# A change to a kernel

A Trainium2 kernel in Tile for eight cores. Each change is traced through the code before it is run; then its result is given, and at the end why.

## The inputs

From the reference program:

~~~python
kernel_name = 'mk_vit_tower_postln_d2_tok_img1024_r4_f86a9c'
~~~

The reference program's inputs, by name, type and shape, before any split over the cores:

~~~text
x: bfloat16 [32, 3, 96, 96]
L0_tok_W: bfloat16 [256, 768]
L0_tok_b: bfloat16 [256]
L0_tok_cls_token: bfloat16 [1, 1, 256]
L0_tok_pos_embedding: bfloat16 [1, 37, 256]
L0_attn_q_heads: bfloat16 [256, 256]
L0_attn_k_heads: bfloat16 [256, 256]
L0_attn_v_heads: bfloat16 [256, 256]
L0_attn_output_proj: bfloat16 [256, 256]
L0_ffn_Wr: bfloat16 [8, 256]
L0_ffn_We: bfloat16 [8, 256, 256]
L1_attn_w_q: bfloat16 [16, 64, 256]
L1_attn_w_k: bfloat16 [16, 64, 256]
L1_attn_w_v: bfloat16 [16, 64, 256]
L1_attn_w_o: bfloat16 [1024, 256]
L1_ffn_w_gate: bfloat16 [1024, 256]
L1_ffn_w_up: bfloat16 [1024, 256]
L1_ffn_w_down: bfloat16 [256, 1024]
~~~

## The kernel

This version passes the check below.

~~~python
import numpy as np
import ml_dtypes
from concourse import mybir
import concourse.bass as bass
BF = mybir.dt.bfloat16
F32 = mybir.dt.float32
F16 = mybir.dt.float16
ACT = mybir.ActivationFunctionType
ALU = mybir.AluOpType
AX = mybir.AxisListType.X
NEG = -1.0e30
T = 148
S = 37
def input_shard_spec():
    return {"x": (("core_a", "core_b", "hbm"), None, None, None)}
def _constants():
    c = np.zeros((128, 576), np.float32)
    c[:, 0:128] = np.eye(128)
    for i in range(2):
        c[0:S, 128 + 64 * i:128 + 64 * i + S] = np.eye(S)
    r = np.arange(S)
    for i in range(2):
        c[S, 128 + 64 * i + S:128 + 64 * i + 64] = 1.0
    c[S, 256:256 + S] = -1.0
    c[0:S, 256:256 + S] = np.where(r[None, :] <= r[:, None], 0.0, NEG)
    for b in range(4):
        c[0:S, 336 + S * b:336 + S * b + S] = np.eye(S)
        c[S, 336 + S * b] = 1.0
        c[S + 1, 336 + S * b + 1:336 + S * b + S] = 1.0
    t = np.arange(74)
    c[0:74, 488:488 + 74] = (t[:, None] < t[None, :]) & (t[:, None] // S == t[None, :] // S)
    return c.astype(ml_dtypes.bfloat16)
def _max_constants():
    c = np.zeros((128, 128 + S), np.float32)
    r = np.arange(S)
    spare = [64 * i + t for i in range(2) for t in range(S, 64)][:S]
    for i in range(2):
        c[64 * i:64 * i + S, 64 * i:64 * i + 64] = 1.0
        c[64 * i:64 * i + S, 128:128 + S] = np.eye(S)
        c[spare, 64 * i + r] = 1.0
    c[spare, 128:128 + S] = np.where(r[:, None] <= r[None, :], 0.0, NEG)
    return c.astype(ml_dtypes.bfloat16)
def kernel(tc, ins, outs):
    nc = tc.nc
    ins = {k: v[(slice(None),) * len(v.shape)] for k, v in ins.items()}
    out = outs[0][:, :, :].flatten_outer_dims()
    V, A, P, PE, SP = nc.vector, nc.scalar, nc.gpsimd, nc.tensor, nc.sync
    def bc(ap, shape):
        return ap.to_broadcast(shape)
    def view(ap, dims, off=0):
        return bass.AP(ap.tensor, ap.offset + off, [list(ap.ap[0])] + [list(d) for d in dims])
    ET = mybir.EngineType
    with tc.sbuf_pool(name="w", bufs=1) as wp, tc.sbuf_pool(name="a", bufs=1) as ap_, \
            tc.sbuf_pool(name="rot", bufs=2) as rp, tc.psum_pool(name="ps", bufs=1) as pp, \
            tc.manual_schedule(engines={ET.Pool, ET.PE, ET.DVE, ET.Activation}):
        def bk(i, dt=F32, name="bk"):
            return pp.tile([128, 512 if dt == F32 else 1024], dt, name=name, tag=f"b{i}")
        xn = wp.tile([72, 1536], BF, name="xn")
        SP.dma_start(out=xn[:], in_=ins["x"].rearrange("b c (h p) w -> (b c h) (p w)", p=16))
        cst = wp.tile([128, 576], BF, name="cst")
        A.dma_start(out=cst[:], in_=nc.inline_tensor(_constants(), name="kconst")[:, :])
        A.preload_act_table_set("natural_log_exp_and_others")
        def wT(name, key2d, rows, cols):
            t = wp.tile([128, cols // 128 * rows], BF, name=name)
            SP.dma_start_transpose(out=t[:].rearrange("p (a r) -> p a r", r=rows), in_=key2d)
            return t
        wtok = wT("wtok", ins["L0_tok_W"], 256, 768)
        add = wp.tile([39, 256], BF, name="add")
        A.dma_start(out=add[0:S, :], in_=ins["L0_tok_pos_embedding"][0, :, :])
        A.dma_start(out=add[S:S + 1, :], in_=ins["L0_tok_cls_token"][0, :, :])
        A.dma_start(out=add[S + 1:S + 2, :], in_=ins["L0_tok_b"].unsqueeze(0))
        wq0 = wT("wq0", ins["L0_attn_q_heads"], 256, 256)
        wk0 = wT("wk0", ins["L0_attn_k_heads"], 256, 256)
        cmx = wp.tile([128, 128 + S], BF, name="cmx")
        SP.dma_start(out=cmx[:], in_=nc.inline_tensor(_max_constants(), name="kmaxconst")[:, :])
        wv0 = wT("wv0", ins["L0_attn_v_heads"], 256, 256)
        wo0 = wT("wo0", ins["L0_attn_output_proj"], 256, 256)
        wr = wp.tile([8, 256], BF, name="wr")
        SP.dma_start(out=wr[:], in_=ins["L0_ffn_Wr"])
        ws = [wT("wg", ins["L1_ffn_w_gate"], 1024, 256), wT("wu", ins["L1_ffn_w_up"], 1024, 256)]
        we = wp.tile([128, 2, 8, 256], BF, name="we")
        for ic in range(2):
            SP.dma_start(out=we[:, ic], in_=ins["L0_ffn_We"][:, ic * 128:ic * 128 + 128, :].rearrange("e p f -> p e f"))
        wq1 = wT("wq1", ins["L1_attn_w_q"].rearrange("h d c -> (h d) c"), 1024, 256)
        wk1 = wT("wk1", ins["L1_attn_w_k"].rearrange("h d c -> (h d) c"), 1024, 256)
        ws.append(wT("wd", ins["L1_ffn_w_down"], 256, 1024))
        wv1 = wT("wv1", ins["L1_attn_w_v"].rearrange("h d c -> (h d) c"), 1024, 256)
        wo1 = wp.tile([128, 8, 256], BF, name="wo1")
        SP.dma_start(out=wo1[:], in_=ins["L1_attn_w_o"].rearrange("(a p) c -> p a c", p=128))
        ident = cst[:, 0:128]
        idp = cst[:, 128:256]
        maskq = cst[:, 256:256 + S]
        bones = cmx[:, 0:128]
        id2 = cmx[:, 128:128 + S]
        sel = cst[0:39, 336:336 + T]
        lt = cst[0:74, 488:562]
        pT = ap_.tile([128, 6, T], BF, name="pT")
        h0 = ap_.tile([128, 2, 4, 64], F16, name="h0")
        h2 = ap_.tile([128, 2, 4, 64], F16, name="h2")
        qT = ap_.tile([128, 4, 4, 64], F16, name="qT")
        kT = ap_.tile([128, 4, 4, 64], F16, name="kT")
        q1 = ap_.tile([128, 8, 4, 64], F16, name="q1")
        k1 = ap_.tile([128, 8, 4, 64], F16, name="k1")
        wq0p = wp.tile([128, 2, 16, 32], BF, name="wq0p")
        wk0p = wp.tile([128, 2, 16, 32], BF, name="wk0p")
        v0 = ap_.tile([128, 2, 16, 17], F16, name="v0")
        v1 = ap_.tile([128, 2, 16, 65], F16, name="v1")
        pt0 = ap_.tile([128, 32 * S + 32], F16, name="pt0")
        pt1 = ap_.tile([128, 2, 16 * S + 32], F16, name="pt1")
        eps = wp.tile([128, 1], F32, name="eps")
        id16 = wp.tile([128, 128], F16, name="id16")
        id32 = wp.tile([128, 128], F32, name="id32")
        ones32 = wp.tile([128, 128], F32, name="ones32")
        xr = wp.tile([72, 6, 16, 16], BF, name="xr")
        m1536 = wp.tile([128, 74], F16, name="m1536")
        id127 = wp.tile([128, 128], F32, name="id127")
        def pad(t):
            return t.rearrange("p a b t -> p (a b) t")[:, :, S:64]
        P.memset(wq0p[:].rearrange("p a h d -> p (a h) d")[:, :, 16:32], 0.0)
        P.memset(view(pT[:], [[T, 6], [S, 4]]), 0.0)
        P.memset(wk0p[:].rearrange("p a h d -> p (a h) d")[:, :, 16:32], 0.0)
        P.memset(pad(h0[:]), 0.0)
        P.memset(eps[:], 1e-5)
        P.tensor_copy(xr[:, 5], view(xn[:], [[96, 16], [1, 16]], 16 * 5))
        P.tensor_copy(id16[:], ident)
        P.memset(pad(qT[:]), 0.0)
        P.memset(pad(kT[:]), 0.0)
        P.memset(v0[:, :, :, 16:17], 1.0)
        P.memset(pt0[:, 32 * S:], 1.0)
        P.memset(pt1[:, :, 16 * S:], 1.0)
        P.memset(ones32[:], 1.0)
        P.tensor_copy(wk0p[:, :, :, 0:16].rearrange("p a h d -> p (a h) d"), wk0[:].rearrange("p (h d) -> p h d", d=16))
        P.memset(pad(h2[:]), 0.0)
        P.memset(v1[:, :, :, 64:65], 1.0)
        P.memset(pad(q1[:]), 0.0)
        P.memset(pad(k1[:]), 0.0)
        P.tensor_copy(id32[:], ident)
        P.memset(m1536[:], -1536.0)
        wz = wp.tile([128, 512], BF, name="wz")
        V.memset(wz[:], 0.0)
        def warm(b, n, cols=512):
            t = bk(b, name="warm")
            for _ in range(n):
                PE.matmul(t[:, 0:cols], wz[:, 0:128], wz[:, 0:cols], start=True, stop=True)
        warm(7, 6)
        V.tensor_copy(xr[:, 0:3], view(xn[:], [[16, 3], [96, 16], [1, 16]]))
        A.copy(xr[:, 3:5], view(xn[:], [[16, 2], [96, 16], [1, 16]], 48))
        pbs = []
        for half in range(2):
            pb = bk(half, BF, "pb")
            for wpi in range(6):
                PE.transpose(pb[:, wpi * 72:wpi * 72 + 72],
                             xr[:, wpi, half * 8:half * 8 + 8, :].rearrange("p a b -> p (a b)"), ident[0:72, 0:72])
            pbs.append(pb)
        def mask_mm(t, m, n8):
            PE.matmul(t[:, 0:n8 * S], idp, bc(m.unsqueeze(1), [128, n8, S]), start=True, stop=False)
        sb4 = [bk(4 + j, name="s0") for j in range(4)]
        for j in range(2):
            mask_mm(sb4[j], maskq, 8)
        for half in range(2):
            for c in range(3):
                src = view(pbs[half][:], [[18, 4], [1, 6], [72, 6]], c * 6)
                dst = view(pT[:], [[S, 4], [6, 6], [1, 6]], (c * 2 + half) * T + 1)
                if half == 0:
                    V.tensor_copy(dst, src)
                else:
                    A.copy(dst, src)
        V.tensor_copy(wq0p[:, :, :, 0:16].rearrange("p a h d -> p (a h) d"), wq0[:].rearrange("p (h d) -> p h d", d=16))
        hb_ = [bk(2 + ec, name="hps") for ec in range(2)]
        for ks in ((0, 2, 4), (1, 3, 5)):
            for ec in range(2):
                for k in ks:
                    PE.matmul(hb_[ec][:, 0:T], wtok[:, k * 256 + ec * 128:k * 256 + ec * 128 + 128], pT[:, k, :],
                              start=(k == 0), stop=False)
                if ks[0] == 1:
                    PE.matmul(hb_[ec][:, 0:T], add[:, ec * 128:ec * 128 + 128], sel, start=False, stop=True)
        V.tensor_copy(h0[:, 0, :, 0:S], hb_[0][:, 0:T].rearrange("p (b t) -> p b t", t=S))
        A.copy(h0[:, 1, :, 0:S], hb_[1][:, 0:T].rearrange("p (b t) -> p b t", t=S))
        z = [None, None]
        def ztok(p):
            z[p] = bk(0 if p == 0 else 6, name="z1")
            PE.matmul(z[p][0:74, 0:256], wz[:, 0:74], wz[:, 0:256], start=True, stop=False)
            for ic in range(2):
                PE.matmul(z[p][0:74, ic * 128:ic * 128 + 128], h0c[:, ic, p * 74:p * 74 + 74], id16[:], start=False, stop=False)
        for j in range(2, 4):
            mask_mm(sb4[j], maskq, 8)
        n = 0
        for gg in range(2):
            for w, dst in ((wq0p, qT), (wk0p, kT)):
                b_ = bk((1, 2, 3, 1)[n], name="qk")
                for g2 in range(2):
                    g = gg * 2 + g2
                    for ic in range(2):
                        PE.matmul(b_[:, g2 * T:g2 * T + T], w[:, ic, 4 * g:4 * g + 4, :].rearrange("p h d -> p (h d)"),
                                  h0[:, ic, :, 0:S], start=(ic == 0), stop=(ic == 1))
                d = dst[:, gg * 2:gg * 2 + 2, :, 0:S].rearrange("p a b t -> p (a b) t")
                sr = b_[:, 0:2 * T].rearrange("p (a t) -> p a t", t=S)
                if n % 2 == 0:
                    V.tensor_copy(d, sr)
                else:
                    A.copy(d, sr)
                n += 1
        negm = ap_.tile([128, 4, 8], BF, name="negm")
        a0 = ap_.tile([128, 2, 256], F16, name="a0")
        def heads0(banks, lw, rw, first, last):
            for p in range(2):
                for g in range(4):
                    for i in range(2):
                        for j in range(4):
                            PE.matmul(banks[j][64 * i:64 * i + 64, (p * 4 + g) * S:(p * 4 + g) * S + S],
                                      lw[32 * j:32 * j + 16, g, 2 * p + i, :], rw[32 * j:32 * j + 16, g, 2 * p + i, 0:S],
                                      start=(first and p == 0 and g == 0), stop=(last and p == 1 and g == 3))
        wsum = ap_.tile([128, 3, 4], F32, name="wsum")
        wabs = ap_.tile([128, 1024], BF, name="wabs")
        NS = (4, 4, 4)
        def abs_act(k, c):
            n = 2048 // NS[k]
            A.activation(wabs[:, 0:n], ws[k][:, c * n:c * n + n], ACT.Abs, accum_out=wsum[:, k, c:c + 1])
        dneg = ap_.tile([128, 4, 8, S], BF, name="dneg")
        def neg_max(nm, sb, dn, eng):
            V.tensor_reduce(out=nm, in_=sb[:, 0:8 * S].rearrange("p (h k) -> p h k", k=S),
                            axis=AX, op=ALU.max, negate=True)
            if eng is not None:
                diag(nm, dn, eng)
        def diag(nm, dn, eng):
            eng.tensor_tensor(out=dn, in0=bc(nm.unsqueeze(2), [128, 8, S]), in1=bc(id2.unsqueeze(1), [128, 8, S]),
                              op=ALU.mult)
        def values0(p, t):
            for ic in range(2):
                PE.matmul(t, h0[:, ic, 2 * p:2 * p + 2, :].rearrange("p a b -> p (a b)"),
                          wv0[:, ic * 256:ic * 256 + 256], start=(ic == 0), stop=(ic == 1))
        def v0_dst(p):
            return v0[:, p, :, 0:16]
        vb0 = bk(0, name="vb")
        values0(0, vb0[:, 0:256])
        A.copy(v0_dst(0), vb0[:, 0:256].rearrange("p (h d) -> p h d", d=16))
        h0c = ap_.tile([128, 2, T], F16, name="h0c")
        A.copy(h0c[:].rearrange("p a (b t) -> p (a b) t", t=S), h0[:].rearrange("p a b t -> p (a b) t")[:, :, 0:S])
        heads0(sb4, qT, kT, False, True)
        for j in range(4):
            neg_max(negm[:, j, :], sb4[j], dneg[:, j], P if j < 2 else None)
        for j in (2, 3):
            diag(negm[:, j, :], dneg[:, j], V)
        st4 = [bk(1 + j, name="st0") for j in range(4)]
        heads0(st4, kT, qT, True, False)
        def exp0(j):
            PE.matmul(st4[j][:, 0:8 * S], bones, dneg[:, j], start=False, stop=True)
            A.activation(pt0[:, j * 8 * S:(j + 1) * 8 * S], st4[j][:, 0:8 * S], ACT.Exp, scale=0.25)
        obs = [bk(7, name="o0"), None]
        def pv0(p, j):
            for g in range(4):
                h = 4 * g + j
                for i in range(2):
                    c0 = (j * 8 + p * 4 + g) * S
                    PE.matmul(obs[p][64 * i:64 * i + 64, h * 17:h * 17 + 17], pt0[64 * i:64 * i + S, c0:c0 + 64],
                              v0[64 * i:64 * i + S, p, h, :], start=True, stop=True)
        exp0(0)
        vb1 = bk(5, name="vb")
        values0(1, vb1[:, 0:256])
        V.tensor_copy(v0_dst(1), vb1[:, 0:256].rearrange("p (h d) -> p h d", d=16))
        ztok(0)
        for j in (2, 1, 3):
            exp0(j)
        pv0(0, 0)
        pv0(0, 2)
        pv0(0, 1)
        pv0(0, 3)
        abs_act(0, 0)
        abs_act(0, 1)
        rs0 = ap_.tile([128, 2, 16], F32, name="rs0")
        aT = ap_.tile([128, 2, T], F16, name="aT")
        obs[1] = bk(5, name="o0")
        for j in range(4):
            pv0(1, j)
        ztok(1)
        o3s = [obs[p][:, 0:272].rearrange("p (h d) -> p h d", d=17) for p in range(2)]
        for p in range(2):
            V.reciprocal(rs0[:, p, :], o3s[p][:, :, 16])
            V.tensor_tensor(out=a0[:, p, :].rearrange("p (h d) -> p h d", d=16), in0=o3s[p][:, :, 0:16],
                            in1=bc(rs0[:, p, :].unsqueeze(2), [128, 16, 16]), op=ALU.mult)
            tb = bk(2 + p, F16, "at")
            for ic in range(2):
                PE.transpose(tb[:, ic * 128:ic * 128 + 128], a0[:, p, ic * 128:ic * 128 + 128], id16[:])
            if p == 0:
                warm(4, 1)
            A.copy(view(aT[:], [[T, 2], [S, 2], [1, S]], p * 74), view(tb[:], [[128, 2], [64, 2], [1, S]]))
        wb_ = bk(1, BF, "wrb")
        for ic in range(2):
            PE.transpose(wb_[:, ic * 8:ic * 8 + 8], wr[:, ic * 128:ic * 128 + 128], ident[0:8, 0:8])
        abs_act(0, 2)
        for p in range(2):
            for ic in range(2):
                PE.matmul(z[p][0:74, 0:256], aT[:, ic, p * 74:p * 74 + 74], wo0[:, ic * 256:ic * 256 + 256],
                          start=False, stop=(ic == 1))
        ide5 = wp.tile([128, 128], F32, name="ide5")
        P.tensor_scalar(out=ide5[:], in0=ident, scalar1=1e-5, scalar2=0.0, op0=ALU.mult, op1=ALU.add)
        lneps = wp.tile([74, 1], F32, name="lneps")
        P.memset(lneps[:], float(np.log(1e-5)))
        P.tensor_scalar(out=id127[:], in0=ident, scalar1=127.0, scalar2=0.0, op0=ALU.mult, op1=ALU.add)
        wrT = ap_.tile([128, 2, 8], BF, name="wrT")
        V.tensor_copy(wrT[:].rearrange("p a e -> p (a e)"), wb_[:, 0:16])
        def ln_rstd(rs):
            A.activation(rs[:, 1:2], rs[:, 0:1], ACT.Exp, scale=-0.5)
        def ln_stats(zz, nm, fill=None, st6=None, rstd=True):
            mv = rp.tile([74, 2], F32, name=nm + "mv")
            rs = rp.tile([74, 2], F32, name=nm + "rs")
            if st6 is None:
                st6 = rp.tile([74, 6], F32, name=nm + "s")
                V.bn_stats(out=st6[:], in_=zz)
            if fill is not None:
                next(fill)
            V.bn_aggr(out=mv[:], in_=st6[:])
            A.activation(rs[:, 0:1], mv[:, 1:2], ACT.Ln, bias=eps[0:74, :])
            if rstd:
                ln_rstd(rs)
            return mv, rs
        def ln_apply(zz, dst, mr):
            V.tensor_scalar(out=dst, in0=zz, scalar1=mr[0][:, 0:1], scalar2=mr[1][:, 1:2],
                            op0=ALU.subtract, op1=ALU.mult)
        wmean = ap_.tile([128, 3], F32, name="wmean")
        winv = ap_.tile([128, 3], F32, name="winv")
        qw = [[wp.tile([128, 1024], BF, name=f"qw{k}{ic}") for ic in range(2)] for k in range(3)]
        def wmean_mm(k, b):
            mb = bk(b, name="wm")
            PE.matmul(mb[:, 0:NS[k]], ones32[:], wsum[:, k, 0:NS[k]], start=True, stop=True)
            return mb
        def wmean_of(k, mb):
            tot = rp.tile([128, 1], F32, name="wtot")
            V.tensor_reduce(out=tot[:], in_=mb[:, 0:NS[k]], axis=AX, op=ALU.add)
            yield
            V.tensor_scalar(out=wmean[:, k:k + 1], in0=tot[:], scalar1=1.0 / 262144.0, scalar2=1e-5,
                            op0=ALU.mult, op1=ALU.max)
            yield
            V.reciprocal(winv[:, k:k + 1], wmean[:, k:k + 1])
            yield
        def tern_a(k, ic, eng=P):
            eng.tensor_scalar(out=qw[k][ic][:], in0=ws[k][:, ic * 1024:ic * 1024 + 1024], scalar1=winv[:, k:k + 1],
                            scalar2=192.0, op0=ALU.mult, op1=ALU.add)
        def tern_b(k, ic):
            V.tensor_scalar(out=qw[k][ic][:], in0=qw[k][ic][:], scalar1=191.0, scalar2=193.0, op0=ALU.max, op1=ALU.min)
        def tern_c(k, ic):
            P.tensor_scalar(out=qw[k][ic][:], in0=qw[k][ic][:], scalar1=1.0, scalar2=-192.0, op0=ALU.mult, op1=ALU.add)
        h1b = ap_.tile([74, 2, 256], F16, name="h1b")
        h1T = ap_.tile([128, 2, T], F16, name="h1T")
        zz = [z[p][0:74, 0:256] for p in range(2)]
        ms = [ln_stats(zz[p], "ln1") for p in range(2)]
        for p in range(2):
            ln_apply(zz[p], h1b[:, p, :], ms[p])
        warm(2, 4)
        abs_act(0, 3)
        ye = [ap_.tile([74, 5, 256], F16, name=f"ye{p}") for p in range(2)]
        lbs, wks = [None, None], [None, None]
        ybs = {}
        def trans1(p):
            tb = bk(4 - p, F16, name="h1t")
            for ic in range(2):
                PE.transpose(tb[:, ic * 74:ic * 74 + 74], h1b[:, p, ic * 128:ic * 128 + 128], id16[0:74, 0:74])
            A.copy(h1T[:, :, p * 74:p * 74 + 74], tb[:, 0:148].rearrange("p (a t) -> p a t", a=2))
        def logits(p):
            lbs[p] = bk(7 if p == 0 else 5, name="lg")
            for ic in range(2):
                PE.matmul(lbs[p][0:74, 0:8], h1T[:, ic, p * 74:p * 74 + 74], wrT[:, ic, :], start=(ic == 0), stop=(ic == 1))
        def gate():
            G = [{}, {}]
            for p in range(2):
                G[p]["m8"] = rp.tile([74, 8], F32, name="m8")
                V.max(out=G[p]["m8"][:], in_=lbs[p][0:74, 0:8])
            for p in range(2):
                nv1 = rp.tile([74, 1], F32, name="nv1")
                V.tensor_scalar(out=nv1[:], in0=G[p]["m8"][:, 0:1], scalar1=-1.0, scalar2=None, op0=ALU.mult)
                mk = rp.tile([74, 8], BF, name="mk")
                V.tensor_scalar(out=mk[:], in0=lbs[p][0:74, 0:8], scalar1=G[p]["m8"][:, 1:2], scalar2=None, op0=ALU.is_ge)
                ex = rp.tile([74, 8], F32, name="ex")
                A.activation(ex[:], lbs[p][0:74, 0:8], ACT.Exp, bias=nv1[:])
                cm = bk(1 + p, name="cm")
                PE.matmul(cm[0:74, 0:8], lt, mk[:], start=True, stop=True)
                G[p].update(ex=ex, cm=cm)
            mb0 = G[1]["cm"][:, 16:20]
            PE.matmul(mb0, ones32[:], wsum[:, 0, :], start=True, stop=True)
            w0 = wmean_of(0, mb0)
            for p in range(2):
                we_ = rp.tile([74, 8], F32, name="we_")
                den = rp.tile([74, 1], F32, name="den")
                V.scalar_tensor_tensor(out=we_[:], in0=lbs[p][0:74, 0:8], scalar=G[p]["m8"][:, 1:2], in1=G[p]["ex"][:],
                                       op0=ALU.is_ge, op1=ALU.mult, accum_out=den[:])
                G[p].update(we=we_, den=den)
            next(w0)
            for p in range(2):
                rden = rp.tile([74, 1], F32, name="rden")
                V.reciprocal(rden[:], G[p]["den"][:])
                wk = rp.tile([74, 8], F32, name="wk")
                V.scalar_tensor_tensor(out=wk[:], in0=G[p]["cm"][0:74, 0:8], scalar=13.5, in1=G[p]["we"][:],
                                       op0=ALU.is_lt, op1=ALU.mult)
                G[p].update(rden=rden, wk=wk)
            next(w0)
            for p in range(2):
                wkn = rp.tile([74, 8], F32, name="wkn")
                V.tensor_scalar(out=wkn[:], in0=G[p]["wk"][:], scalar1=G[p]["rden"][:], scalar2=None, op0=ALU.mult)
                wks[p] = wkn
            next(w0)
            for ic in range(2):
                tern_a(0, ic)
        YB = (4, 3, 7, 5)
        def experts(p, t):
            yb = bk(YB[t], name="yb")
            for ic in range(2):
                PE.matmul(yb[0:74, :], h1T[:, ic, p * 74:p * 74 + 74],
                          we[:, ic, 2 * t:2 * t + 2, :].rearrange("p a f -> p (a f)"), start=(ic == 0), stop=(ic == 1))
            ybs[p, t] = yb
        def weigh_a(p, t):
            A.activation(ye[p][:, t, :], ybs[p, t][0:74, 0:256], ACT.Copy, scale=wks[p][:, 2 * t:2 * t + 1])
        def weigh_b(p, t, alone=False):
            w, y, src = wks[p][:, 2 * t + 1:2 * t + 2], ye[p][:, t, :], ybs[p, t][0:74, 256:512]
            if alone:
                V.tensor_scalar(out=ye[p][:, 4, :], in0=src, scalar1=w, scalar2=None, op0=ALU.mult)
            else:
                V.scalar_tensor_tensor(out=y, in0=src, scalar=w, in1=y, op0=ALU.mult, op1=ALU.add)
        z2 = [None, None]
        def comb(p, ts, last=True):
            for t in ts:
                PE.matmul(z2[p][0:74, 0:256], id16[0:74, 0:74], ye[p][:, t, :], start=False, stop=(t == ts[-1] and last))
        trans1(0)
        warm(2, 1)
        trans1(1)
        for p in range(2):
            z2[p] = bk(0 if p == 0 else 6, name="z2")
            PE.matmul(z2[p][0:74, 0:256], id16[0:74, 0:74], h1b[:, p, :], start=True, stop=False)
        logits(0)
        logits(1)
        abs_act(1, 0)
        experts(0, 0)
        gate()
        abs_act(1, 1)
        for t in range(1, 4):
            experts(0, t)
        weigh_b(0, 1, True)
        for t in (0, 2, 3, 1):
            weigh_a(0, t)
        for t in (0, 2, 3):
            weigh_b(0, t)
        YB = (1, 2, 4, 7)
        for t in range(4):
            experts(1, t)
        comb(0, (4, 0, 2, 1, 3))
        weigh_b(1, 0, True)
        for t in (1, 2, 3, 0):
            weigh_a(1, t)
        for t in (1, 2, 3):
            weigh_b(1, t)
        comb(1, (4, 1, 2, 0, 3))
        abs_act(1, 2)
        sb2 = [[bk(1 + 2 * p + r, name="s1") for r in range(2)] for p in range(2)]
        for p in range(2):
            for r in range(2):
                mask_mm(sb2[p][r], maskq, 8)
        h2b = ap_.tile([74, 2, 256], F16, name="h2b")
        zz = [z2[p][0:74, 0:256] for p in range(2)]
        ms = []
        for p in range(2):
            ms.append(ln_stats(zz[p], "ln2"))
        abs_act(1, 3)
        warm(5, 3)
        ln_apply(zz[0], h2b[:, 0, :], ms[0])
        ln_apply(zz[1], h2b[:, 1, :], ms[1])
        for ic in range(2):
            tern_b(0, ic)
            tern_c(0, ic)
        for p in range(2):
            if p == 1:
                warm(7, 1)
                mb1 = wmean_mm(1, 5)
            tb = bk(7 if p == 1 else 0, F16, "h2t")
            for ic in range(2):
                PE.transpose(tb[:, ic * 74:ic * 74 + 74], h2b[:, p, ic * 128:ic * 128 + 128], id16[0:74, 0:74])
            A.copy(h2[:, :, 2 * p:2 * p + 2, 0:S], tb[:, 0:148].rearrange("p (a i t) -> p a i t", a=2, i=2))
        for _ in wmean_of(1, mb1):
            pass
        for ic in range(2):
            tern_a(1, ic)
        warm(0, 1)
        abs_act(2, 0)
        abs_act(2, 1)
        n = 0
        for c0, cn in ((0, 3), (3, 3), (6, 2)):
            for w, dst in ((wq1, q1), (wk1, k1)):
                b_ = bk((0, 6, 5, 7, 0, 6)[n], name="qk1")
                for c in range(cn):
                    for ic in range(2):
                        PE.matmul(b_[:, c * T:c * T + T], w[:, ic * 1024 + (c0 + c) * 128:ic * 1024 + (c0 + c) * 128 + 128],
                                  h2[:, ic, :, 0:S], start=(ic == 0), stop=(ic == 1))
                d = dst[:, c0:c0 + cn, :, 0:S].rearrange("p a b t -> p (a b) t")
                sr = b_[:, 0:cn * T].rearrange("p (a t) -> p a t", t=S)
                if n % 2 == 0:
                    V.tensor_copy(d, sr)
                else:
                    A.copy(d, sr)
                n += 1
        dneg1 = ap_.tile([128, 2, 2, 8, S], BF, name="dneg1")
        negm1 = ap_.tile([128, 2, 2, 8], BF, name="negm1")
        a1 = ap_.tile([128, 2, 1024], F16, name="a1")
        rs1 = ap_.tile([128, 2, 16], F32, name="rs1")
        yT = ap_.tile([128, 8, T], F16, name="yT")
        def heads1(banks, p, lw, rw, first, last):
            for c in range(8):
                for i in range(2):
                    for r in range(2):
                        PE.matmul(banks[r][64 * i:64 * i + 64, c * S:c * S + S],
                                  lw[64 * r:64 * r + 64, c, 2 * p + i, :], rw[64 * r:64 * r + 64, c, 2 * p + i, 0:S],
                                  start=(first and c == 0), stop=(last and c == 7))
        def values(p, hh, b, eng):
            b_ = bk(b, name="v1b")
            for ic in range(2):
                PE.matmul(b_[:], h2[:, ic, 2 * p:2 * p + 2, :].rearrange("p a b -> p (a b)"),
                          wv1[:, ic * 1024 + hh * 512:ic * 1024 + hh * 512 + 512], start=(ic == 0), stop=(ic == 1))
            d, src = v1[:, p, hh * 8:hh * 8 + 8, 0:64], b_[:].rearrange("p (h d) -> p h d", d=64)
            if eng is V:
                V.tensor_copy(d, src)
            else:
                A.copy(d, src)
        st2 = [None, None]
        tern_b(1, 0)
        values(0, 0, 5, A)
        abs_act(2, 2)
        abs_act(2, 3)
        for p in range(2):
            heads1(sb2[p], p, q1, k1, False, True)
        neg_max(negm1[:, 0, 0, :], sb2[0][0], dneg1[:, 0, 0], P)
        neg_max(negm1[:, 0, 1, :], sb2[0][1], dneg1[:, 0, 1], None)
        neg_max(negm1[:, 1, 0, :], sb2[1][0], dneg1[:, 1, 0], P)
        diag(negm1[:, 0, 1, :], dneg1[:, 0, 1], V)
        neg_max(negm1[:, 1, 1, :], sb2[1][1], dneg1[:, 1, 1], None)
        diag(negm1[:, 1, 1, :], dneg1[:, 1, 1], V)
        tern_b(1, 1)
        for ic in range(2):
            tern_c(1, ic)
        for p in range(2):
            st2[p] = [bk(((0, 6), (5, 7))[p][r], name="st1") for r in range(2)]
            heads1(st2[p], p, k1, q1, True, False)
        def exps(p):
            for r in range(2):
                PE.matmul(st2[p][r][:, 0:8 * S], bones, dneg1[:, p, r], start=False, stop=True)
                A.activation(pt1[:, p, r * 8 * S:(r + 1) * 8 * S], st2[p][r][:, 0:8 * S], ACT.Exp, scale=0.125)
        values(0, 1, 1, A)
        exps(0)
        mb2 = wmean_mm(2, 2)
        for _ in wmean_of(2, mb2):
            pass
        for ic in range(2):
            tern_a(2, ic)
        values(1, 0, 3, V)
        exps(1)
        GR = ((0, 6), (6, 6), (12, 4))
        z3 = [None, None]
        obs = {}
        def pv(p, gi):
            h0_, hn = GR[gi]
            ob = bk(((0, 6, 2), (7, 1, 5))[p][gi], name="o1")
            for hh in range(hn):
                h = h0_ + hh
                for i in range(2):
                    c0 = ((h % 2) * 8 + h // 2) * S
                    PE.matmul(ob[64 * i:64 * i + 64, hh * 65:hh * 65 + 65], pt1[64 * i:64 * i + S, p, c0:c0 + 64],
                              v1[64 * i:64 * i + S, p, h, :], start=True, stop=True)
            obs[p, gi] = ob[:, 0:hn * 65].rearrange("p (h d) -> p h d", d=65)
        def rec(p, gi):
            h0_, hn = GR[gi]
            V.reciprocal(rs1[:, p, h0_:h0_ + hn], obs[p, gi][:, :, 64])
        def norm(p, gi):
            h0_, hn = GR[gi]
            V.tensor_tensor(out=a1[:, p, h0_ * 64:(h0_ + hn) * 64].rearrange("p (h d) -> p h d", d=64),
                            in0=obs[p, gi][:, :, 0:64],
                            in1=bc(rs1[:, p, h0_:h0_ + hn].unsqueeze(2), [128, hn, 64]), op=ALU.mult)
        yts = [None, None]
        def ytrans(p, gi, b=None, o=None):
            c0, cn = ((0, 3), (3, 3), (6, 2))[gi]
            if b is not None:
                yts[p] = bk(b, F16, "yt")
                o = 0
            else:
                o = c0
            for c in range(cn):
                PE.transpose(yts[p][:, (o + c) * 128:(o + c) * 128 + 128], a1[:, p, (c0 + c) * 128:(c0 + c) * 128 + 128], id16[:])
        def yevac(p, c0, cn, eng=None, o=0):
            (A.copy if eng is None else V.tensor_copy)(view(yT[:], [[T, cn], [S, 2], [1, S]], c0 * T + p * 74),
                                                       view(yts[p][:], [[128, cn], [64, 2], [1, S]], o * 128))
        def proj(p, cs, first=False, last=False):
            if first:
                z3[p] = bk(0 if p == 0 else 6, name="z3")
                PE.matmul(z3[p][0:74, 0:256], id16[0:74, 0:74], h2b[:, p, :], start=True, stop=False)
            for c in cs:
                PE.matmul(z3[p][0:74, 0:256], yT[:, c, p * 74:p * 74 + 74], wo1[:, c, :], start=False,
                          stop=(last and c == 5))
        def norm_act(p, gi, a=0, n=4):
            h0_, hn = GR[gi]
            for h in range(h0_ + a, h0_ + a + n):
                A.activation(a1[:, p, h * 64:h * 64 + 64], obs[p, gi][:, h - h0_, 0:64], ACT.Copy, scale=rs1[:, p, h:h + 1])
        values(1, 1, 4, A)
        for gi in (2, 0, 1):
            pv(0, gi)
        for gi in (2, 0, 1):
            pv(1, gi)
        rec(0, 2)
        norm_act(0, 2)
        rec(0, 0)
        rec(0, 1)
        norm(0, 0)
        rec(1, 2)
        norm(0, 1)
        ytrans(0, 2, 4)
        norm_act(1, 2, 0, 2)
        yevac(0, 6, 2)
        ytrans(0, 0, 3)
        ytrans(0, 1)
        norm_act(1, 2, 2, 2)
        yevac(0, 0, 3)
        yevac(0, 3, 3, o=3)
        proj(0, (6, 7), True)
        warm(2, 1)
        proj(0, (0, 1, 2))
        rec(1, 0)
        rec(1, 1)
        norm(1, 0)
        norm(1, 1)
        for ic in range(2):
            tern_b(2, ic)
            tern_c(2, ic)
        ytrans(1, 2, 4)
        yevac(1, 6, 2)
        ytrans(1, 0, 3, 0)
        yevac(1, 0, 3)
        proj(0, (3, 4, 5), last=True)
        ytrans(1, 1, 5, 0)
        yevac(1, 3, 3, V)
        proj(1, (6, 7, 0, 1, 2, 3, 4), True)
        proj(1, (5,), last=True)
        every = wp.tile([74, 2, 8, 256], BF, name="every")
        mine = wp.tile([74, 2, 256], BF, name="mine")
        dz = ap_.tile([74, 2, 256], F32, name="dz")
        h3 = ap_.tile([74, 2, 256], F32, name="h3")
        xqT = ap_.tile([128, 2, T], BF, name="xqT")
        c3s = ap_.tile([74, 2], F32, name="c3s")
        c3w = ap_.tile([74, 2], F32, name="c3w")
        wd127 = ap_.tile([128, 1], F32, name="wd127")
        P.tensor_scalar(out=wd127[:], in0=wmean[:, 2:3], scalar1=1.0 / 127.0, scalar2=0.0, op0=ALU.mult, op1=ALU.add)
        mg2u = ap_.tile([128, 1], F32, name="mg2u")
        P.tensor_tensor(out=mg2u[:], in0=wmean[:, 0:1], in1=wmean[:, 0:1], op=ALU.mult)
        P.tensor_tensor(out=mg2u[:], in0=mg2u[:], in1=wmean[:, 1:2], op=ALU.mult)
        dbs = [None, None]
        def offset(p):
            dbs[p] = bk((2, 5)[p], name="db")
            for c in range(8):
                PE.matmul(dbs[p][0:74, 0:256], m1536[:], qw[2][c // 4][:, c % 4 * 256:c % 4 * 256 + 256],
                          start=(c == 0), stop=False)
        st = [{}, {}]
        e3 = ap_.tile([74, 2], F32, name="e3")
        def V_bn(p):
            st6 = rp.tile([74, 6], F32, name="ln3s")
            V.bn_stats(out=st6[:], in_=z3[p][0:74, 0:256])
            return st6
        def q_a(p, st6=None, es=True, mid=None):
            mr = st[p]["mr"] = ln_stats(z3[p][0:74, 0:256], "ln3", st6=st6, rstd=False)
            if mid is not None:
                mid()
            q_es(p)
            if es:
                ln_rstd(mr[1])
        def q_es(p):
            mr = st[p]["mr"]
            es = st[p]["es"] = rp.tile([74, 1], F32, name="es")
            A.activation(es[:], mr[1][:, 0:1], ACT.Exp, scale=0.5, bias=lneps[:])
        def q_b(p):
            V.tensor_scalar(out=dz[:, p, :], in0=z3[p][0:74, 0:256], scalar1=st[p]["mr"][0][:, 0:1], scalar2=None,
                            op0=ALU.subtract)
        def q_c(p):
            am = rp.tile([74, 1], F32, name="am")
            V.tensor_reduce(out=am[:], in_=dz[:, p, :], axis=AX, op=ALU.max, apply_absolute_value=True)
            st[p]["am"] = am
        def q_d(p):
            rstd = st[p]["mr"][1][:, 1:2]
            ds = rp.tile([74, 1], F32, name="ds")
            V.tensor_scalar(out=ds[:], in0=st[p]["am"][:], scalar1=st[p]["es"][:], scalar2=1.0 / 127.0,
                            op0=ALU.max, op1=ALU.mult)
            st[p]["ds"] = ds
            isx = rp.tile([74, 1], F32, name="isx")
            P.tensor_tensor(out=isx[:], in0=ds[:], in1=rstd, op=ALU.mult)
            c3 = c3s[:, p:p + 1]
            P.tensor_tensor(out=c3, in0=isx[:], in1=isx[:], op=ALU.mult)
            P.tensor_tensor(out=c3, in0=c3, in1=isx[:], op=ALU.mult)
            P.tensor_tensor(out=c3, in0=c3, in1=mg2u[0:74, :], op=ALU.mult)
            P.tensor_tensor(out=c3w[:, p:p + 1], in0=c3, in1=wd127[0:74, :], op=ALU.mult)
            P.tensor_scalar(out=h3[:, p, :], in0=dz[:, p, :], scalar1=rstd, scalar2=0.0, op0=ALU.mult, op1=ALU.add)
        def q_e(p):
            sx = rp.tile([74, 1], F32, name="sx")
            V.reciprocal(sx[:], st[p]["ds"][:])
            st[p]["sx"] = sx
        def q_f(p):
            xq = rp.tile([74, 256], F16, name="xq")
            if p == 0:
                A.activation(xq[:], dz[:, p, :], ACT.Copy, scale=st[p]["sx"][:], bias=1536.0)
            else:
                V.tensor_scalar(out=xq[:], in0=dz[:, p, :], scalar1=st[p]["sx"][:], scalar2=1536.0, op0=ALU.mult, op1=ALU.add)
            tb = bk(3, F16, "xqt")
            for ic in range(2):
                PE.transpose(tb[:, ic * 74:ic * 74 + 74], xq[:, ic * 128:ic * 128 + 128], id16[0:74, 0:74])
            st[p]["tb"] = tb
        def q_g(p):
            src = st[p]["tb"][:, 0:148].rearrange("p (a t) -> p a t", a=2)
            if p == 0:
                A.activation(xqT[:, :, p * 74:p * 74 + 74], src, ACT.Copy, bias=-1536.0)
            else:
                V.tensor_scalar(out=xqT[:, :, p * 74:p * 74 + 74], in0=src, scalar1=-1536.0, scalar2=None, op0=ALU.add)
        hi = ap_.tile([128, 2, 8, 74], F32, name="hi")
        hm = ap_.tile([128, 2, 74], F32, name="hm")
        r2s, ubs = {}, {}
        def gu_mm(p, half, up):
            b_ = bk((((0, 1), (6, 0)), ((4, 7), (3, 4)))[up][p][half], name="ub" if up else "gb")
            for c in range(4):
                c_ = half * 4 + c
                for ic in range(2):
                    PE.matmul(b_[:, c * 74:c * 74 + 74], qw[up][ic][:, c_ * 128:c_ * 128 + 128],
                              xqT[:, ic, p * 74:p * 74 + 74], start=(ic == 0), stop=(ic == 1))
            if up:
                ubs[p, half] = b_
            else:
                r = r2s[p, half] = rp.tile([128, 296], F32, name=f"r{half}")
                A.activation(r[:], b_[:, 0:296], ACT.Relu)
        def square(p, half):
            r2 = rp.tile([128, 296], F32, name=f"q{half}")
            A.activation(r2[:], r2s[p, half][:], ACT.Square)
            r2s[p, half] = r2
        def hi_mul(p, half):
            V.tensor_tensor(out=hi[:, p, half * 4:half * 4 + 4, :].rearrange("p c t -> p (c t)"), in0=r2s[p, half][:],
                            in1=ubs[p, half][:, 0:296], op=ALU.mult)
        def hi_max(p):
            V.tensor_reduce(out=hm[:, p, :], in_=hi[:, p].rearrange("p c t -> p t c"), axis=AX, op=ALU.max,
                            apply_absolute_value=True)
        hq = ap_.tile([128, 2, 8, 74], F16, name="hq")
        hs = ap_.tile([128, 2, 8, 74], F32, name="hs")
        z4 = ap_.tile([74, 2, 256], F32, name="z4")
        hx = ap_.tile([74, 2], F32, name="hx")
        stp = ap_.tile([74, 2], F32, name="stp")
        hts, shs, bbs = [None, None], [None, None], [None, None]
        def hm_T(p):
            tb = hts[p] = bk((1, 6)[p], name="hmt")
            PE.matmul(tb[0:74, 128:129], ide5[0:74, 0:74], e3[:, p:p + 1], start=True, stop=True)
            PE.transpose(tb[0:74, 0:128], hm[:, p, :], id32[:])
        def h_scale(p):
            V.tensor_reduce(out=hx[:, p:p + 1], in_=hts[p][0:74, 0:129], axis=AX, op=ALU.max)
            sh = shs[p] = rp.tile([74, 1], F32, name="sh")
            V.reciprocal(sh[:], hx[:, p:p + 1])
            P.tensor_tensor(out=stp[:, p:p + 1], in0=hx[:, p:p + 1], in1=c3w[:, p:p + 1], op=ALU.mult)
        def h_bcast(p):
            bbs[p] = bk((7, 0)[p], name="shb")
            PE.matmul(bbs[p][:, 0:74], bc(shs[p][:], [74, 128]), id127[0:74, 0:74], start=True, stop=True)
        def h_quant(p, c0, cn, eng=V):
            b_ = bbs[p]
            if eng is P:
                b_ = rp.tile([128, 74], F32, name="shc")
                A.copy(b_[:], bbs2[:, 0:74])
            eng.tensor_tensor(out=hs[:, p, c0:c0 + cn, :], in0=hi[:, p, c0:c0 + cn, :],
                            in1=bc(b_[:, 0:74].unsqueeze(1), [128, cn, 74]), op=ALU.mult)
            if eng is V:
                hq_of(p, c0, cn)
        def hq_of(p, c0, cn):
            A.activation(hq[:, p, c0:c0 + cn, :], hs[:, p, c0:c0 + cn, :], ACT.Copy, bias=1536.0)
        def down(p, c0, cn):
            for c in range(c0, c0 + cn):
                PE.matmul(dbs[p][0:74, 0:256], hq[:, p, c, :], qw[2][c // 4][:, c % 4 * 256:c % 4 * 256 + 256],
                          start=False, stop=(c == 7))
        zz = [z4[:, p, :] for p in range(2)]
        def z4_of(p):
            V.scalar_tensor_tensor(out=zz[p], in0=dbs[p][0:74, 0:256], scalar=stp[:, p:p + 1], in1=h3[:, p, :],
                                   op0=ALU.mult, op1=ALU.add)
        q_a(0)
        q_b(0)
        q_c(0)
        offset(0)
        st6 = V_bn(1)
        q_d(0)
        q_a(1, st6, es=False, mid=lambda: (q_e(0), q_f(0)))
        q_b(1)
        q_g(0)
        ln_rstd(st[1]["mr"][1])
        for half in range(2):
            gu_mm(0, half, 0)
        q_c(1)
        q_d(1)
        q_e(1)
        q_f(1)
        for half in range(2):
            square(0, half)
        q_g(1)
        for half in range(2):
            gu_mm(0, half, 1)
        hi_mul(0, 0)
        V.reciprocal(e3[:], c3s[:])
        hi_mul(0, 1)
        for half in range(2):
            gu_mm(1, half, 0)
        for half in range(2):
            square(1, half)
            gu_mm(1, half, 1)
        hi_max(0)
        hi_mul(1, 0)
        offset(1)
        hm_T(0)
        hi_mul(1, 1)
        h_scale(0)
        warm(3, 2)
        hi_max(1)
        h_bcast(0)
        bbs2 = bk(1, name="shb2")
        PE.matmul(bbs2[:, 0:74], bc(shs[0][:], [74, 128]), id127[0:74, 0:74], start=True, stop=True)
        hm_T(1)
        warm(3, 2)
        h_quant(0, 4, 4, P)
        h_quant(0, 0, 4)
        hq_of(0, 4, 4)
        h_scale(1)
        h_bcast(1)
        down(0, 0, 8)
        for c0, cn in ((0, 2), (2, 3), (5, 3)):
            h_quant(1, c0, cn)
            down(1, c0, cn)
        z4_of(0)
        m0 = ln_stats(zz[0], "ln4")
        z4_of(1)
        m1 = ln_stats(zz[1], "ln4")
        ln_apply(zz[0], mine[:, 0, :], m0)
        ln_apply(zz[1], mine[:, 1, :], m1)
        ov = out.rearrange("(r p t) c -> p t r c", r=8, p=2)
        with tc.collective(replica_groups=[list(range(8))], shared_outs=[every[:]], sems=2) as cc:
            incs = [cc.remote_dma_broadcast_einops(every[:, p], mine[:, p], remote_sem=cc.sems[p],
                                                   repeat="R p f -> S p R f") for p in range(2)]
            for p in range(2):
                cc.wait_inc(cc.sems[p], incs[p], acquire=[every[:, p]])
                SP.dma_start(out=ov[p], in_=every[:, p])
~~~

## The check

Each version is built for the chip and then run in the instruction-level simulator with its race detector on. The run must end, and the outputs must be finite and agree with the reference within bounds. A version can fail by a data race, a semaphore race, a deadlock, NaN or inf, wrong values, a read of memory that it has not written, or a refusal by the build. The simulator fills memory that was never written with NaN and refuses most reads of bytes that still belong to an earlier tile. Tile gives a tile its slot at its first write; tiles of one tag take their slots in the order in which the code first writes them, while other ready work may be reordered; a deadlock over slots is found when the kernel is built.

## Change 1, to the kernel above

~~~diff
--- before.py
+++ after.py
@@ -242,7 +242,9 @@
         for j in (2, 3):
             diag(negm[:, j, :], dneg[:, j], V)
         st4 = [bk(1 + j, name="st0") for j in range(4)]
+        warm(0, 2)
         heads0(st4, kT, qT, True, False)
+        warm(0, 1)
         def exp0(j):
             PE.matmul(st4[j][:, 0:8 * S], bones, dneg[:, j], start=False, stop=True)
             A.activation(pt0[:, j * 8 * S:(j + 1) * 8 * S], st4[j][:, 0:8 * S], ACT.Exp, scale=0.25)
@@ -542,11 +544,7 @@
                 A.activation(pt1[:, p, r * 8 * S:(r + 1) * 8 * S], st2[p][r][:, 0:8 * S], ACT.Exp, scale=0.125)
         values(0, 1, 1, A)
         exps(0)
-        mb2 = wmean_mm(2, 2)
-        for _ in wmean_of(2, mb2):
-            pass
-        for ic in range(2):
-            tern_a(2, ic)
+        w2 = wmean_of(2, wmean_mm(2, 2))
         values(1, 0, 3, V)
         exps(1)
         GR = ((0, 6), (6, 6), (12, 4))
@@ -601,8 +599,13 @@
             pv(1, gi)
         rec(0, 2)
         norm_act(0, 2)
+        next(w2)
         rec(0, 0)
+        next(w2)
         rec(0, 1)
+        next(w2)
+        for ic in range(2):
+            tern_a(2, ic)
         norm(0, 0)
         rec(1, 2)
         norm(0, 1)
~~~

### Trace

1. Hunks in order.
   - Hunk 1 adds `warm(0, 2)` before `heads0(st4, kT, qT, True, False)` and `warm(0, 1)` after it. It touches tag `b0` (PSUM bank 0), `wz` and PE only.
   - Hunk 2 replaces `mb2 = wmean_mm(2, 2)`, its full drain and `tern_a(2, ic)` with `w2 = wmean_of(2, wmean_mm(2, 2))`. It touches tag `b2`, `wsum[:, 2]`, `wtot`, `wmean[:, 2]`, `winv[:, 2]` and `qw[2]`.
   - Hunk 3 places three `next(w2)` calls around `rec(0, 2)`, `rec(0, 0)` and `rec(0, 1)`, then `tern_a(2, ic)` on Pool.

2. Hunk 1, tag `b0`. The first writes before it are `pb` for half 0, then `vb0` by `values0(0, vb0[:, 0:256])`. The two new `warm` tiles follow, then `z[0]` in `ztok(0)`. The only reader of `vb0` is `A.copy(v0_dst(0), ...)`, traced ahead of `heads0(sb4, ...)`. Could PE wait on a later Activation instruction? No: that copy needs only PE's `values0(0)`, which is already behind it. The `warm` tiles have no reader, so each is released after its own matmuls.

3. Hunk 1, accumulation. `warm` writes `t[:, 0:512]` as fp32, 2048 bytes, exactly one bank, with `start=True`. The Trainium skill's PSUM page says such a matmul clears written-bits over its own bank and the quadrants it writes. The open `st4` groups are in banks 1 to 4, so their bits stay. `z[0]` later opens bank 0 with `start=True` over columns 0 to 255 and accumulates only there. Operands are `wz[:, 0:128]` and `wz[:, 0:512]`, memset on DVE before the first `warm(7, 6)`. This hunk closes clean.

4. Hunk 2, what runs when. `wmean_of` contains `yield`, so it is a generator and its body waits for `next`. Its argument is evaluated at the call, so `wmean_mm(2, 2)` runs at once: `bk(2, name="wm")` and a matmul into `mb[:, 0:4]`. The previous holder of `b2` is `sb2[0][1]`, whose reader `neg_max(negm1[:, 0, 1, :], ...)` is already traced. All four columns of `wsum[:, 2]` come from `abs_act(2, 0)` through `abs_act(2, 3)`, also already traced. The matmul itself is sound, but `mb` now holds bank 2 until `V.tensor_reduce(out=tot[:], in_=mb[:, 0:NS[k]], ...)`, which is the first `next(w2)`.

5. Does anything claim tag `b2` before that first `next`? `pv` picks `((0, 6, 2), (7, 1, 5))[p][gi]`. The loop `for gi in (2, 0, 1): pv(0, gi)` starts with gi = 2, so `pv(0, 2)` takes bank 2. Its middle trip, gi = 0, takes bank 0, and its last, gi = 1, takes bank 6. The p = 1 loop takes 5, 7 and 1. Thus `pv(0, 2)` is the next first write of tag `b2`, whose pool has `bufs=1`. It needs `mb` released, and the release depends on all accessors of `mb`, including the deferred reduce.

6. Can the reduce run while `pv(0, 2)` waits? DVE order from here is: the `values(1, 0, 3, V)` copy, then `rec(0, 2)`, then the first `next(w2)` with the reduce. `rec(0, 2)` is `V.reciprocal(rs1[:, 0, 12:16], obs[0, 2][:, :, 64])`, and `obs[0, 2]` is the bank 2 tile written by `pv(0, 2)`. The context opens `tc.manual_schedule(engines={ET.Pool, ET.PE, ET.DVE, ET.Activation})`, so DVE keeps the written order.

7. The cycle follows: the first write of `pv(0, 2)` on PE waits for the release of `mb`. That release waits for the reduce on DVE. The reduce is behind `rec(0, 2)` on DVE. `rec(0, 2)` reads what `pv(0, 2)` writes. Nothing outside the loop breaks it. In the earlier text the three steps were drained before `values(1, 0, 3, V)`, so the bank was free at `pv(0, 2)`.

8. Hunk 3, the rest. The steps would otherwise be in order: reduce, scale to `wmean`, reciprocal to `winv`, three yields matched by three `next` calls. `tern_a(2, ic)` precedes `tern_b(2, ic)`, and `wd127` reads `wmean[:, 2:3]` later on Pool. `wtot` alone rotates in `rp`, with its earlier uses finished. No other fault shows.

9. Weighing: bank 0 warming is harmless, while the delayed reduce of `mb` closes a loop through bank 2 on every schedule that keeps DVE in written order. Only moving the reduce ahead of `rec(0, 2)` on DVE would escape. The forecast is a deadlock over a slot, most likely reported at build.

Verdict before the run: it deadlocks (chance of passing: 4 in 100).

### Result

The version deadlocked.

~~~text
concourse.bass_interp.DeadlockException: Deadlock detected!
Tile o1_974 (needed by I-975, InstMatmult from kernel.py::560) is waiting for a slot of tag 'b2' of pool 'ps' (bufs=1); all of that tag's slots are held by wm_960.
If the tiles on a line above must be live at the same time, raise bufs= for their tag or give some of them another tag.
Core 0, ins I-976, InstMatmult from kernel.py::560 deadlocked waiting for instruction I-975, InstMatmult from kernel.py::560 to start in instruction I-976
Core 0, ins I-977, InstMatmult from kernel.py::560 deadlocked waiting for instruction I-976, InstMatmult from kernel.py::560 to start in instruction I-977
Core 0, ins I-979, InstMatmult from kernel.py::560 deadlocked waiting for instruction I-977, InstMatmult from kernels/tile_own_9
~~~

## Trying a fix

Steps 4 to 7 found this fault. `o1_974` is the bank 2 tile of `pv(0, 2)`, and `wm_960`, the `mb` of `wmean_mm(2, 2)`, holds the one slot of `b2`. A repair must put the reduce ahead of `rec(0, 2)` on DVE; tracing it before the `pv` loops does that.

~~~diff
--- before.py
+++ after.py
@@ -593,4 +593,5 @@
             for h in range(h0_ + a, h0_ + a + n):
                 A.activation(a1[:, p, h * 64:h * 64 + 64], obs[p, gi][:, h - h0_, 0:64], ACT.Copy, scale=rs1[:, p, h:h + 1])
+        next(w2)
         values(1, 1, 4, A)
         for gi in (2, 0, 1):
@@ -600,5 +601,4 @@
         rec(0, 2)
         norm_act(0, 2)
-        next(w2)
         rec(0, 0)
         next(w2)
~~~

The reduce needs only the `wm` matmul, already ahead on PE, and now precedes `rec(0, 2)` on DVE, so bank 2 is released before `pv(0, 2)` must write it. Three `next` calls remain, so `winv[:, 2:3]` is written before `tern_a(2, ic)`. The scale and reciprocal touch SBUF only and hold no bank. The remaining risk is a fault in the bank 0 warming that the deadlock hid; its holder `vb0` has its reader traced earlier, so this risk is small. Chance of passing: 94 in 100.

The patched version passed the check.

The run confirms that the deadlock is gone; nothing was run on a chip. The patch cures the fault for the check. It gives up one deferral, the reduce behind `rec(0, 2)`; the scale and reciprocal stay deferred. No run tested the added `warm` calls alone. "A repair must put the reduce ahead" is too strong: by the code, `wmean_mm(2, 1)` would also do, since tag `b1` is next claimed by `pv(1, 1)`, behind `pv(0, 2)` on PE.

## Why change 1 failed

A tile keeps its slot until its last accessor, as Tile's releases work, and a generator's reader is placed where `next` advances it, not where the generator is made. With `bufs=1`, that reader may not stand, in an engine's kept order, behind work that waits for the tag's next writer, whether for its result or for an instruction kept in order behind it. Before the change, the full drain of `wmean_of(2, mb2)` ahead of `values(1, 0, 3, V)` protected these lines.

On a chip. The build stops while the instructions are being ordered, so no program exists and nothing reaches a chip.

The trace in hindsight. The forecast of the trace was right, and steps 4 to 7 decided it.

A false step: 8, "`wtot` alone rotates in `rp`". Many tiles come from `rp`, among them `m8`, `nv1`, `ex` and `wkn`. Within `wmean_of` it is the one tile from that pool, and nothing rested on the phrase. Step 9's "Only moving the reduce ahead" is too narrow as well: it holds for reordering DVE, but a suitable other tag for one of the two tiles would also break the cycle. The verdict did not rest on that.

The added `warm(0, 2)` and `warm(0, 1)`, judged harmless, remain in the patched version, which passed. The deadlock agrees with step 6's reading that `manual_schedule` keeps DVE in written order.

To carry over. When a drained generator is turned into one advanced later, check whether the tile passed to it keeps a `bufs=1` tag, and whether an instruction written on the reader's engine before the deferred read waits, directly or through other engines' kept order, for that tag's next writer.
